# A change to a kernel

A Trainium2 kernel in raw Bass. Each change is traced through the code before it is run; then its result is given, and at the end why.

## The inputs

From the reference program:

~~~python
kernel_name = 'mk_vit_tower_cls_d1_tok_img4096_r4_869221'
~~~

The reference program's inputs, by name, type and shape:

~~~text
x: float32 [32, 128, 64, 2]
cls_tok: float32 [1, 1, 1024]
L0_tok_log_dt: float32 [128]
L0_tok_B: float32 [128, 64, 2]
L0_tok_inv_A_real: float32 [128, 64]
L0_tok_A_imag: float32 [128, 64]
L0_attn_Wq: float32 [1024, 1024]
L0_attn_Wk: float32 [256, 1024]
L0_attn_Wv: float32 [256, 1024]
L0_attn_Wo: float32 [1024, 1024]
L0_ffn_w: float32 [1024, 1024]
L0_ffn_b: float32 [1024]
~~~

## The kernel

This version passes the check below. Parts that the changes do not touch are left out, as marked.

~~~python
from contextlib import ExitStack
import math
import numpy as np
import concourse.bass as bass
from concourse import mybir
F32 = mybir.dt.float32
F32R = mybir.dt.float32r
BF16 = mybir.dt.bfloat16
I32 = mybir.dt.int32
ALU = mybir.AluOpType
ACT = mybir.ActivationFunctionType
AX = mybir.AxisListType
# ... lines 13 to 71 left out
def number(tile):
    return 2 * tile[0] + tile[1]
def exists(tile, count):
    return not isinstance(tile[0], int) or 0 <= number(tile) < count
def at_least(eng, sem, value):
    if isinstance(value, int) and value <= 0:
# ... lines 78 to 110 left out
def mix_stage(nc, x, log_dt, B, inv_A, A_im, consts, h_dram, pool_a, pool_b, cst, ident_b, half_c, rows_stored,
# ... lines 112 to 117 left out
    with ExitStack() as ctx:
# ... lines 119 to 282 left out
        def _(act):
            def copy_round(r):
# ... lines 285 to 287 left out
                if kind == "x":
                    nc.scalar.copy(c1[:, :, 4 * i:4 * i + 4].rearrange("p h c -> p c h"),
                                   bank[:].rearrange("p (c h) -> p c h", c=4)).then_inc(turned_out, 1)
                elif kind == "swap":
                    hs = NH // XR
                    nc.scalar.copy(c2[:, i * hs:(i + 1) * hs, :].rearrange("p h c -> p (h c)"),
                                   bank[:]).then_inc(turned_out, 1)
                else:
                    nc.scalar.copy(rates[:], bank[:, 0:2 * P].rearrange("p (q h) -> p q h", q=2)).then_inc(turned_out, 1)
# ... lines 297 to 324 left out
            for k in range(NCP):
                for half in range(2):
                    if k >= 1:
                        act.wait_ge(rows_stored[half], 16 * JB // 2 * k)
                    for i in range(PAIRS):
                        act.wait_ge(rows_ready, unit(k, half, i + 1))
                        nc.scalar.copy(ho[:, half, 2 * i:2 * i + 2, :],
# ... lines 332 to 453 left out
def attention_stage(nc, cls, h_dram, ctx_dram, tail_dram, ml_dram, v0_dram, pool_a, x_end_r, weights_r, cst, half_c, h_stored,
# ... lines 455 to 460 left out
    with ExitStack() as ctx:
# ... lines 462 to 555 left out
        def first(t):
            return isinstance(t[0], int) and number(t) == 0
        def last_rows(t):
            return isinstance(t[0], int) and number(t) == NB
# ... lines 560 to 570 left out
        with nc.Block() as block:
            @block.sync
            def _(sp):
                def load(t):
                    if not isinstance(t[0], int) or number(t) >= 2:
# ... lines 576 to 586 left out
                def body(t):
# ... lines 588 to 590 left out
                    if exists(shifted(t, 2), NB) and not (isinstance(t[0], int) and number(t) < 0):
                        load(shifted(t, 2))
                    if isinstance(t[0], int) and number(t) == 1:
# ... lines 594 to 623 left out
            def _(pool):
# ... lines 625 to 628 left out
                def rope_sum(t, blk):
                    cols = KV if blk == 0 else BK
                    rows = slice(0, NB if last_rows(t) else P)
                    pool.wait_ge(rot_ready, NBLK * number(t) + blk + 1)
                    if last_rows(t):
# ... lines 634 to 687 left out
            def _(pe):
                PARTS = ((xT_hi, x_end_hi, w_hi), (xT_hi, x_end_hi, w_lo), (xT_lo, x_end_lo, w_hi))
                def project(t, n0, n1):
                    for n in range(n0, n1):
# ... lines 692 to 695 left out
                        if r == 0:
# ... lines 697 to 699 left out
                            if blk == 0 and last_rows(t):
# ... lines 701 to 706 left out
                        lhs = end_part[:, e, :] if last_rows(t) else x_part[:, t[1], e, tok:tok + P]
# ... lines 708 to 835 left out
            def _(act):
                def store_k(t):
                    act.wait_ge(k_turned, number(t) + 1)
                    nc.scalar.copy(kT[:, t[1]], Y_BANK[:, 0:HALVES * P].rearrange("p (a k) -> p a k", a=HALVES)
                                   ).then_inc(k_stored, 1)
                def store_q(t, half):
                    act.wait_ge(q_turned, 2 * number(t) + half + 1)
                    nc.scalar.copy(qT[:, half], Y_BANK[:].rearrange("p (q k) -> p q k", q=GQ)).then_inc(q_stored, 1)
# ... lines 844 to 852 left out
                def split_x(n, r):
                    act.wait_ge(x_turned, 2 * number(n) + r + 1)
                    at_least(act, x_saved, number(n) - 1)
                    nc.scalar.copy(xT_hi[:, n[1], 4 * r:4 * r + 4, 1:WHOLE],
                                   Y_BANK[:].rearrange("p (c k) -> p c k", c=4)).then_inc(x_hi, 1)
                def store_p(b, g):
                    act.wait_ge(p_turned, STEPS * number(b) + g + 1)
                    at_least(act, weighed, 2 * number(b) + g // 4 - 1)
                    nc.scalar.copy(pT[:, g // 4, g % 4, :], PT_BANK[:]).then_inc(p_stored, 1)
                def context(b, half):
# ... lines 863 to 866 left out
                    nc.scalar.copy(ctxo[:, half, :], Y_BANK[:]).then_inc(ctx_ready, 1)
# ... lines 868 to 890 left out
                for r, (kind, i) in enumerate(ROUNDS):
                    act.wait_ge(turned, r + 1)
                    if kind == "x":
                        nc.scalar.copy(xT_hi[:, :, 4 * i:4 * i + 4, 0],
                                       ps[r % 4][:].rearrange("p (c k) -> p c k", c=4)[:, :, 0].unsqueeze(1)
                                       .to_broadcast([P, 2, 4])).then_inc(hi_done, 1)
                    else:
                        nc.scalar.copy(w_hi[:, i % EC, (i // EC) * BK:(i // EC + 1) * BK], ps[r % 4][:]
# ... lines 899 to 903 left out
            def _(v):
# ... lines 905 to 927 left out
                def rotate(t, blk):
# ... lines 929 to 932 left out
                    if last_rows(t):
# ... lines 934 to 949 left out
                def store_v(t):
                    bank = PROJ[t[1]]
                    if last_rows(t):
                        V.tensor_copy(v_end[0:NB], bank[0:NB, KV:2 * KV]).then_inc(v_stored, 1)
                        return
                    if not isinstance(t[0], int) or number(t) >= 2:
# ... lines 956 to 965 left out
                def row_maximum(b, g):
                    n = STEPS * number(b) + g
                    if g == 0 and (not isinstance(b[0], int) or number(b) >= 2):
# ... lines 969 to 1080 left out
def ffn_stage(nc, bias, h_dram, ctx_dram, tail_dram, scale_dram, out, pool_a, pool_b, wo_r, ctx_r, cst, ident_b, half_c,
              wo_in, w_in):
    NT = NB + 1
    HALVES = L // BK
    with ExitStack() as ctx:
# ... lines 1086 to 1115 left out
        ctx_loaded = [sem(f"ctx_loaded{i}") for i in range(2)]
# ... lines 1117 to 1119 left out
        cT_hi, cT_lo = ctx_r
# ... lines 1121 to 1136 left out
        def turned_ctx(n, r):
            return C_BANK[r][:] if last_rows(n) else ctx_in[:, n[1], r * BK:(r + 1) * BK]
        c_turned = sem("c_turned")
        c_hi = sem("c_hi")
        c_lo = sem("c_lo")
        out_proj = sem("out_proj")
# ... lines 1143 to 1160 left out
        def last_rows(t):
            return isinstance(t[0], int) and number(t) == NB
# ... lines 1163 to 1174 left out
        with nc.Block() as block:
            @block.sync
            def _(sp):
                def load_ctx(n):
                    if not isinstance(n[0], int) or number(n) >= 2:
                        sp.wait_ge(c_lo, 2 * number(n) - 2)
                    src = tail_dram if last_rows(n) else ctx_dram[bass.ds(number(n), 1)].rearrange("a t e -> (a t) e")
                    sp.dma_start(ctx_in[:, n[1], :], src).then_inc(ctx_loaded[n[1]], 16)
                def load_h(n):
                    if not isinstance(n[0], int) or number(n) >= 2:
# ... lines 1185 to 1187 left out
                def store(c):
                    sp.wait_ge(out_ready, number(c) + 1)
                    if last_rows(c):
# ... lines 1191 to 1197 left out
                def body(t):
                    if exists(shifted(t, 2), NT):
                        load_ctx(shifted(t, 2))
                    if exists(shifted(t, 1), NT) and not (isinstance(t[0], int) and number(t) < 0):
                        load_h(shifted(t, 1))
                    if exists(shifted(t, -2), NT):
# ... lines 1204 to 1210 left out
                sp.dma_start(ctx_in[:, 0, :], ctx_dram[0]).then_inc(ctx_loaded[0], 16)
# ... lines 1212 to 1214 left out
                for p in range(2):
                    sp.wait_ge(out_stored[p], 16 * ((NT + 1 - p) // 2 + (p == NB % 2)))
            @block.gpsimd
            def _(pool):
                def body(t):
                    u = number(t)
                    if exists(t, NT):
                        pool.wait_ge(var_ready, u + 1)
                        nc.gpsimd.tensor_tensor(rstd[:], ve[:], half_c[:], ALU.pow).then_inc(rstd_ready, 1)
                        if not isinstance(t[0], int) or u >= 2:
# ... lines 1225 to 1227 left out
                    if exists(c, NT):
# ... lines 1229 to 1235 left out
            def _(pe):
                PARTS = ((cT_hi, wo_hi), (cT_hi, wo_lo), (cT_lo, wo_hi))
                def project(t, half):
                    u = number(t)
                    if half == 0:
                        pe.wait_ge(c_hi, 2 * u + 2)
                        pe.wait_ge(c_lo, 2 * u + 2)
                    at_least(pe, resid, 2 * u + half - 1)
                    for e in range(EC):
                        for part, (c_part, w_part) in enumerate(PARTS):
                            mm = nc.tensor.matmul(O_BANK[half][:], c_part[:, t[1], e, :],
                                                  w_part[:, e, half * BK:(half + 1) * BK],
                                                  start=(e == 0 and part == 0), stop=(e == EC - 1 and part == 2))
                    mm.then_inc(out_proj, 1)
                def turn_last_rows(n, r):
                    pe.wait_ge(ctx_loaded[n[1]], 16 * (n[0] + 1))
                    for q in range(4):
                        mm = nc.tensor.transpose(C_BANK[r][:, q * P:(q + 1) * P],
                                                 ctx_in[:, n[1], (4 * r + q) * P:(4 * r + q + 1) * P], ident)
                    mm.then_inc(c_turned, 1)
                def turn_xq(c):
                    u = number(c)
                    pe.wait_ge(xq_ready, u + 1)
                    at_least(pe, xq_stored, u)
                    for q in range(EC):
                        mm = nc.tensor.transpose(psb[:, q * P:(q + 1) * P], xq[:, c[1], q * P:(q + 1) * P], ident_b[:])
                    mm.then_inc(xq_turned, 1)
                def dense_layer(c, half):
                    u = number(c)
                    if half == 0:
                        pe.wait_ge(xq_stored, u + 1)
                    at_least(pe, scaled, 2 * u + half - 1)
                    for e in range(EC):
                        mm = nc.tensor.matmul(Y_BANK[half][:], xqT[:, c[1], e, :], wq8[:, e, half * BK:(half + 1) * BK],
                                              start=(e == 0), stop=(e == EC - 1))
                    mm.then_inc(dense, 1)
                def turn_wo():
                    for r in range(WO_ROUNDS):
                        b, f = divmod(r, EC)
                        if f == 0:
                            pe.wait_ge(wo_in[b], 16)
                        if r >= 4:
                            pe.wait_ge(wo_hi_done, r - 3)
                            pe.wait_ge(wo_lo_done, r - 3)
                        for q in range(4):
                            mm = nc.tensor.transpose(ps[r % 4][:, q * P:(q + 1) * P],
                                                     won[:, 4 * b + q, f * P:(f + 1) * P], ident)
                        mm.then_inc(wo_turned, 1)
                    pe.wait_ge(wo_hi_done, WO_ROUNDS)
                    pe.wait_ge(wo_lo_done, WO_ROUNDS)
                def turn_w():
                    pe.wait_ge(quantised, EC)
                    for i in range(EC):
                        if i >= 2:
                            pe.wait_ge(w_stored[i % 2], i // 2)
                        for q in range(EC):
                            mm = nc.tensor.transpose(W_BANK[i % 2][:, q * P:(q + 1) * P],
                                                     wq[:, q, i * P:(i + 1) * P], ident_b[:])
                        mm.then_inc(w_turned, 1)
                    for bank in range(2):
                        pe.wait_ge(w_stored[bank], EC // 2)
                def body(t):
                    c, n = shifted(t, -1), shifted(t, 1)
                    first = isinstance(c[0], int) and number(c) == 0
                    if exists(t, NT):
                        project(t, 0)
                    if exists(c, NT) and not first:
                        turn_xq(c)
                    if exists(t, NT):
                        project(t, 1)
                    if first:
                        turn_w()
                        turn_xq(c)
                    if last_rows(n):
                        turn_last_rows(n, 0)
                        turn_last_rows(n, 1)
                    if exists(c, NT):
                        dense_layer(c, 0)
                        dense_layer(c, 1)
                turn_wo()
# ... lines 1316 to 1336 stand in the diff
                        nc.scalar.activation(wq[:, q, :], wn[:, q, :], ACT.Copy, bias=-MAGIC).then_inc(quantised, 1)
                    for i in range(0, EC, 2):
                        act.wait_ge(w_turned, i + 1)
                        nc.scalar.copy(wq8[:, i, :], W_BANK[0]).then_inc(w_stored[0], 1)
                for r in range(WO_ROUNDS):
                    b, f = divmod(r, EC)
                    act.wait_ge(wo_turned, r + 1)
                    nc.scalar.copy(wo_hi[:, f, b * BK:(b + 1) * BK], ps[r % 4][:]).then_inc(wo_hi_done, 1)
                iterations(act, body, store_w)
            @block.vector
            def _(v):
                V = nc.vector
                def residual(t, half):
                    u = number(t)
                    cols = slice(half * BK, (half + 1) * BK)
                    if half == 0:
                        v.wait_ge(h_loaded[t[1]], 16 * (t[0] + 1))
                        at_least(v, biased, u - 1)
                    v.wait_ge(out_proj, 2 * u + half + 1)
                    V.tensor_tensor(h1[:, t[1], cols], O_BANK[half][:], h_in[:, t[1], cols], ALU.add).then_inc(resid, 1)
                    v.wait_ge(resid, 2 * u + half + 1)
                    V.bn_stats(st[:, half, :], h1[:, t[1], cols]).then_inc(stats, 1)
                def variance(t):
                    u = number(t)
                    v.wait_ge(stats, 2 * u + 2)
                    V.memset(gate[:], 0.0)
                    V.bn_aggr(mv[:], st[:].rearrange("p a b -> p (a b)")).then_inc(aggr, 1)
                    v.wait_ge(aggr, u + 1)
                    V.tensor_scalar(ve[:], mv[:, 1:2], 1e-5, None, ALU.add).then_inc(var_ready, 1)
                def split_ctx(n, r):
                    v.wait_ge(c_hi, 2 * number(n) + r + 1)
                    V.tensor_tensor(cT_lo[:, n[1], 4 * r:4 * r + 4, :].rearrange("p c k -> p (c k)"), turned_ctx(n, r),
                                    cT_hi[:, n[1], 4 * r:4 * r + 4, :].rearrange("p c k -> p (c k)").bitcast(F32),
                                    ALU.subtract).then_inc(c_lo, 1)
                def quantise(t):
                    u = number(t)
                    v.wait_ge(rstd_ready, u + 1)
                    V.tensor_scalar(xn[:], h1[:, t[1], :], mv[:, 0:1], rstd[:], ALU.subtract, ALU.mult).then_inc(normed, 1)
                    v.wait_ge(normed, u + 1)
                    V.tensor_reduce(xm[:], xn[:], AX.X, ALU.max, apply_absolute_value=True).then_inc(max_ready, 1)
                    v.wait_ge(max_ready, u + 1)
                    V.tensor_scalar(xs[:, t[1], :], xm[:], 1.0 / 127.0, 1e-8, ALU.mult, ALU.max).then_inc(scale_ready, 1)
                    v.wait_ge(scale_ready, u + 1)
                    V.reciprocal(xi[:], xs[:, t[1], :]).then_inc(inverse_ready, 1)
                    v.wait_ge(inverse_ready, u + 1)
                    V.tensor_scalar(xr[:], xn[:], xi[:], MAGIC, ALU.mult, ALU.add).then_inc(rounded, 1)
                    v.wait_ge(rounded, u + 1)
                    at_least(v, xq_turned, u - 1)
                    V.tensor_scalar(xq[:, t[1], :], xr[:], -MAGIC, None, ALU.add).then_inc(xq_ready, 1)
                def scale_out(c, half):
                    u = number(c)
                    cols = slice(half * BK, (half + 1) * BK)
                    v.wait_ge(dense, 2 * u + half + 1)
                    at_least(v, out_ready, u - 1)
                    V.scalar_tensor_tensor(ya[:, c[1], cols], Y_BANK[half][:], xs[:, c[1], :], w_scale[:, cols],
                                           ALU.mult, ALU.mult).then_inc(scaled, 1)
                def body(t):
                    c, n = shifted(t, -1), shifted(t, 1)
                    if isinstance(t[0], int) and number(t) == 0:
# ... lines 1396 to 1406 stand in the diff
                        quantise(t)
                    if exists(c, NT):
                        scale_out(c, 0)
                        scale_out(c, 1)
                def store_w():
                    for i in range(1, EC, 2):
                        v.wait_ge(w_turned, i + 1)
                        V.tensor_copy(wq8[:, i, :], W_BANK[1]).then_inc(w_stored[1], 1)
                def w_scales():
                    v.wait_ge(w_in, 16)
                    V.tensor_reduce(wmax[:], wn[:], AX.X, ALU.max, apply_absolute_value=True).then_inc(wmax_ready, 1)
                    v.wait_ge(wmax_ready, 1)
                    V.tensor_scalar(wsc[:], wmax[:], 1.0 / 127.0, 1e-8, ALU.mult, ALU.max).then_inc(scales_ready, 1)
                    v.wait_ge(scales_ready, 1)
                    V.reciprocal(winv[:], wsc[:]).then_inc(winv_ready, 1)
                def quantise_w():
                    v.wait_ge(winv_ready, 1)
                    for q in range(EC):
                        V.tensor_scalar(wn[:, q, :], wn[:, q, :], winv[:, q:q + 1], MAGIC, ALU.mult, ALU.add
                                        ).then_inc(w_rounded, 1)
                    v.wait_ge(scales_in, 16)
                for r in range(WO_ROUNDS):
                    b, f = divmod(r, EC)
                    v.wait_ge(wo_hi_done, r + 1)
                    V.tensor_tensor(wo_lo[:, f, b * BK:(b + 1) * BK], ps[r % 4][:],
                                    wo_hi[:, f, b * BK:(b + 1) * BK].bitcast(F32), ALU.subtract).then_inc(wo_lo_done, 1)
                iterations(v, body, quantise_w)
def program(nc, x, cls_tok, log_dt, B, inv_A, A_im, Wq, Wk, Wv, Wo, w, bias, consts, out):
    h_dram = nc.dram_tensor("h_rows", (NB + 1, P, L), F32, kind="Internal").ap()
    ctx_dram = nc.dram_tensor("ctx_turned", (NB, P, L), F32, kind="Internal").ap()
    tail_dram = nc.dram_tensor("ctx_last_rows", (P, L), F32, kind="Internal").ap()
    ml_dram = nc.dram_tensor("softmax_last_rows", (NB, 2 * HEADS), F32, kind="Internal").ap()
    v0_dram = nc.dram_tensor("cls_value", (1, KV), F32, kind="Internal").ap()
    scale_dram = nc.dram_tensor("w_scales", (1, L), F32, kind="Internal").ap()
    with ExitStack() as ctx:
        pool_a, x_end_r, wo_r = shared_pool(
            nc, ctx, "pool_a", POOL_A,
            (("x_end_hi", (EC, P)), ("x_end_lo", (EC, P))),
            (("wo_hi", (EC, L)), ("wo_lo", (EC, L))))
        pool_b, weights_r, ctx_r = shared_pool(
            nc, ctx, "pool_b", POOL_B,
            (("w_hi", (EC, QKV)), ("w_lo", (EC, QKV))),
            (("cT_hi", (2, EC, P)), ("cT_lo", (2, EC, P))))
        qkv_in = [ctx.enter_context(nc.semaphore(f"qkv_in{i}")) for i in range(QKV // BK)]
        wo_in = [ctx.enter_context(nc.semaphore(f"wo_in{i}")) for i in range(L // BK)]
        w_in = ctx.enter_context(nc.semaphore("w_in"))
        cst = ctx.enter_context(nc.sbuf_tensor("cst", [P, C_ALL], F32))
        ident_b = ctx.enter_context(nc.sbuf_tensor("ident_b", [P, P], BF16))
        half_c = ctx.enter_context(nc.sbuf_tensor("half_c", [P, 1], F32))
        h_stored = [ctx.enter_context(nc.semaphore(f"h_stored{i}")) for i in range(2)]
        wqkv, = carve(pool_a, 0, (QKV // P, L))
        won, = carve(pool_b, WO_AT, (EC, L))
        wn, = carve(pool_b, W_AT, (EC, L))
        def load_qkv(sp):
            sp.dma_start(wqkv[:, 0:2, :], Wk.rearrange("(t p) e -> p t e", p=P)).then_inc(qkv_in[0], 16)
            sp.dma_start(wqkv[:, 2:4, :], Wv.rearrange("(t p) e -> p t e", p=P)).then_inc(qkv_in[0], 16)
            for b in range(1, QKV // BK):
                for j in range(4):
                    sp.dma_start(wqkv[DH * j:DH * (j + 1), 4 * b:4 * b + 4, :],
                                 Wq[(b - 1) * BK + j * P:(b - 1) * BK + (j + 1) * P, :]
                                 .rearrange("(q d) e -> d q e", d=DH)).then_inc(qkv_in[b], 16)
        def load_wo(sp):
            for b in range(L // BK):
                sp.dma_start(won[:, 4 * b:4 * b + 4, :],
                             Wo[b * BK:(b + 1) * BK, :].rearrange("(t p) f -> p t f", p=P)).then_inc(wo_in[b], 16)
        def load_w(sp):
            sp.dma_start(wn[:], w.rearrange("(t p) i -> p t i", p=P)).then_inc(w_in, 16)
        mix_stage(nc, x, log_dt, B, inv_A, A_im, consts, h_dram, pool_a[:, QKV // P * L:POOL_A], pool_b, cst, ident_b,
                  half_c, h_stored, load_qkv)
        attention_stage(nc, cls_tok, h_dram, ctx_dram, tail_dram, ml_dram, v0_dram, pool_a, x_end_r, weights_r, cst,
                        half_c, h_stored, qkv_in, load_wo, load_w)
        ffn_stage(nc, bias, h_dram, ctx_dram, tail_dram, scale_dram, out, pool_a, pool_b, wo_r, ctx_r, cst, ident_b, half_c,
                  wo_in, w_in)
_INS = ['x', 'cls_tok', 'L0_tok_log_dt', 'L0_tok_B', 'L0_tok_inv_A_real', 'L0_tok_A_imag', 'L0_attn_Wq',
        'L0_attn_Wk', 'L0_attn_Wv', 'L0_attn_Wo', 'L0_ffn_w', 'L0_ffn_b']
def kernel(**inputs):
    import concourse.bacc as bacc
    from concourse.bass_utils import run_bass_kernel_spmd as run
    nc = bacc.Bacc("TRN2", target_bir_lowering=False, num_devices=1)
    arrays, args = {}, []
# ... lines 1487 to 1495 left out
~~~

## The check

Each version is built for the chip and then run in the instruction-level simulator with its race detector on. The run must end, and the outputs must be finite and agree with the reference within bounds. A version can fail by a data race, a semaphore race, a deadlock, NaN or inf, wrong values, a read of memory that it has not written, or a refusal by the build. The simulator fills memory that was never written with NaN and refuses most reads of bytes that still belong to an earlier tile.

## Change 1, to the kernel above

~~~diff
--- before.py
+++ after.py
@@ -1316,21 +1316,25 @@
                 iterations(pe, body)
             @block.scalar
             def _(act):
+                def split_ctx(n):
+                    if not isinstance(n[0], int) or number(n) >= 2:
+                        act.wait_ge(out_proj, 2 * number(n) - 2)
+                    if not last_rows(n):
+                        act.wait_ge(ctx_loaded[n[1]], 16 * (n[0] + 1))
+                    for r in range(2):
+                        if last_rows(n):
+                            act.wait_ge(c_turned, r + 1)
+                        nc.scalar.copy(cT_hi[:, n[1], 4 * r:4 * r + 4, :].rearrange("p c k -> p (c k)"),
+                                       turned_ctx(n, r)).then_inc(c_hi, 1)
                 def body(t):
                     c, n = shifted(t, -1), shifted(t, 1)
+                    if exists(n, NT) and not last_rows(n):
+                        split_ctx(n)
                     if exists(c, NT):
                         act.wait_ge(xq_turned, number(c) + 1)
                         nc.scalar.copy(xqT[:, c[1], :, :].rearrange("p c k -> p (c k)"), psb[:]).then_inc(xq_stored, 1)
-                    if exists(n, NT):
-                        if not isinstance(n[0], int) or number(n) >= 2:
-                            act.wait_ge(out_proj, 2 * number(n) - 2)
-                        if not last_rows(n):
-                            act.wait_ge(ctx_loaded[n[1]], 16 * (n[0] + 1))
-                        for r in range(2):
-                            if last_rows(n):
-                                act.wait_ge(c_turned, r + 1)
-                            nc.scalar.copy(cT_hi[:, n[1], 4 * r:4 * r + 4, :].rearrange("p c k -> p (c k)"),
-                                           turned_ctx(n, r)).then_inc(c_hi, 1)
+                    if last_rows(n):
+                        split_ctx(n)
                 def store_w():
                     for q in range(EC):
                         act.wait_ge(w_rounded, q + 1)
@@ -1396,11 +1400,15 @@
                         w_scales()
                     if exists(t, NT):
                         residual(t, 0)
+                    if exists(n, NT) and not last_rows(n):
+                        split_ctx(n, 0)
+                        split_ctx(n, 1)
+                    if exists(t, NT):
                         residual(t, 1)
                         variance(t)
                     if isinstance(c[0], int) and number(c) == 0:
                         store_w()
-                    if exists(n, NT):
+                    if last_rows(n):
                         split_ctx(n, 0)
                         split_ctx(n, 1)
                     if exists(t, NT):
~~~

### Trace

1. The diff, hunk by hunk.
   - ACT: the inline block becomes `split_ctx(n)`, with the same waits on `out_proj`, `ctx_loaded` and `c_turned` and the same increment of `c_hi`. For ordinary tiles it moves ahead of the `xqT` copy (`xq_turned`, `psb`, `xq_stored`); for the last rows it stays behind.
   - DVE: for ordinary `n`, the two `split_ctx` calls (wait `c_hi`, write `cT_lo`, increment `c_lo`) move from behind `store_w()` to between `residual(t, 0)` and `residual(t, 1)`. For the last rows they stay behind `store_w()`.
   - Shapes, banks and operands are unchanged.

2. Does the guard rewrite lose or repeat a tile? The old guard was `exists(n, NT)`. The new pair is `exists(n, NT) and not last_rows(n)`, then `last_rows(n)`. Since `NT = NB + 1`, n = NB exists, so the two parts cover the old set once each. With a symbolic `n[0]`, `last_rows` is False and `exists` is True, so the early form runs. `n` is bound at the top of both bodies. Nothing is lost.

3. Is the earlier ACT write of `cT_hi[:, n[1]]` safe against its old readers? At tile t, n = t+1 and the slot was last used by tile t-1. `act.wait_ge(out_proj, 2 * number(n) - 2)` asks for 2t, which is both halves of `project(t-1)`. The matmul group's last instruction carries the increment, and the Trainium skill's TensorE page states that matmuls complete in program order, so PE's reads are over. DVE's read of that `cT_hi` slot ended before PE passed `pe.wait_ge(c_lo, 2 * u + 2)`. The wait moved along with the copy, so that holds.

4. Is the earlier DVE write of `cT_lo[:, n[1]]` safe? It follows `v.wait_ge(c_hi, 2 * number(n) + r + 1)`, which ACT raises only after `out_proj` reached 2t. `project(t-1)`, the last reader of the slot, has ended. For n = 0 and n = 1 the slots have no earlier ffn tile. Closed.

5. Steady state, t = 10. ACT waits for `out_proj` ≥ 20 and `ctx_loaded` of tile 11, then raises `c_hi` to 24, then waits for `xq_turned` ≥ 10. PE runs `project(10, 0)`, `turn_xq(9)` (needing `xq_ready` ≥ 10 from DVE body(9)), `project(10, 1)`, `dense_layer(9, ...)`. DVE runs `residual(10, 0)`, then both splits at `c_hi` 23 and 24, then `residual(10, 1)`. ACT's split needs only `project(9, 1)`, and SP's load of tile 11 needs `c_lo` ≥ 20, raised in DVE body(8) and body(9) for tiles 9 and 10 or earlier. No ring appears here.

6. The first trips differ, because of the weight work: `turn_w()` on PE, `store_w` as a hook on ACT (`iterations(act, body, store_w)`), and `store_w()` inside DVE's body when `number(c) == 0`, so at t = 1. Where does the hook run? The body of `iterations` is left out, but printed waits pin it down.
   - DVE uses the same helper with `quantise_w`, which starts with `v.wait_ge(winv_ready, 1)`. That is raised by `w_scales()`, called from the vector body at `number(t) == 0`. A hook ahead of body(0) would stall the passing kernel.
   - ACT's body(1) has c = 0 and waits for `xq_turned` ≥ 1. PE raises that in `turn_xq(c)`, after `turn_w()`, which starts with `pe.wait_ge(quantised, EC)`. `quantised` is raised only by ACT's `store_w`. A hook after body(1) would also have stalled the passing kernel.
   So the hook lies between body(0) and body(1).

7. What is each engine's order around t = 1?
   - ACT: hook `store_w`, that is, EC activations, then `for i in range(0, EC, 2)` with `act.wait_ge(w_turned, i + 1)`; only then body(1), starting with `split_ctx(2)`.
   - DVE: hook `quantise_w`; body(1): `residual(1, 0)`, `split_ctx(2, 0)`, `split_ctx(2, 1)`, `residual(1, 1)`, `variance(1)`, `store_w()`.
   - PE body(1): `project(1, 0)`, `project(1, 1)`, `turn_w()`, `turn_xq(0)`.
   Tile 2 is not the last-rows tile: the code provides symbolic middle trips with `number(t) >= 2`, so NB exceeds 2, and the early branch is taken.

8. Can DVE reach `store_w()`? `split_ctx(2, 0)` waits for `c_hi` ≥ 2·2 + 0 + 1 = 5. Tiles 0 and 1 raise `c_hi` to 4, in ACT bodies -1 and 0. The fifth increment is in ACT body(1), behind the hook. So DVE needs ACT to finish the hook.

9. Can ACT finish the hook without DVE's `store_w()`? L covers two halves of BK = 512 columns (four 128-column blocks each, as in `4 * r + q`), so EC = 8. PE `turn_w`:
   - i = 0: fills `W_BANK[0]`, `w_turned` 1.
   - i = 1: fills `W_BANK[1]`, `w_turned` 2.
   - i = 2: `pe.wait_ge(w_stored[0], 1)`, met by ACT's copy of i = 0; `w_turned` 3.
   - i = 3: `pe.wait_ge(w_stored[i % 2], i // 2)` is `w_stored[1]` ≥ 1. Its only raiser is DVE's `V.tensor_copy(wq8[:, i, :], W_BANK[1])` in `store_w()`.
   ACT copies i = 0 and i = 2, then waits at i = 4 for `w_turned` ≥ 5. PE stands at 3.

10. The ring is closed: ACT's hook waits for `w_turned` 5 from PE; PE waits for `w_stored[1]` 1 from DVE; DVE waits for `c_hi` 5 from ACT, after its hook. Before the change DVE ran `store_w()` ahead of `split_ctx(2, ...)`, which kept the ring open. The ACT reordering alone would not make it.

11. Remaining places. The last-rows path keeps its order behind the `xqT` copy and PE's `turn_last_rows`, and is never reached. No racing access was found before t = 1.

12. Weighing: the ring in step 10 depends on no timing, only on in-order engine streams and fixed counts. The forecast is a deadlock among ACT, PE and DVE in the second tile of the ffn stage, with `w_turned` at 3, `w_stored[1]` at 0 and `c_hi` at 4.

Verdict before the run: it deadlocks (chance of passing: 3 in 100).

### Result

The version deadlocked.

~~~text
DeadlockException: Deadlock detected!
simulate(): machine quiescent with 56 timeline(s) still parked — deadlock:
  core 0 I-5662: parked on SemWait { wait: SyncWait { sync_type: semaphore, id: 211, ant_name: Some("ffn_var_ready"), wait_mode: sem_ge_imm, wait_value: Some(2), wait_reg: None }, receive_overhead_ns: 35 }
  core 0 I-5969: parked on SemWait { wait: SyncWait { sync_type: semaphore, id: 199, ant_name: Some("ffn_w_stored1"), wait_mode: sem_ge_imm, wait_value: Some(1), wait_reg: None }, receive_overhead_ns: 29 }
~~~

## Trying a fix

Steps 9 and 10 found this ring. `ffn_w_stored1` at least 1 is PE's parked wait in `turn_w`; `ffn_var_ready` at least 2 is Pool's, starved by DVE stopping ahead of `variance(1)`. The repair runs DVE's `store_w()` ahead of `split_ctx(2, 0)`, keeping both early splits.

~~~diff
--- before.py
+++ after.py
@@ -1401,4 +1401,6 @@
                     if exists(t, NT):
                         residual(t, 0)
+                    if isinstance(c[0], int) and number(c) == 0:
+                        store_w()
                     if exists(n, NT) and not last_rows(n):
                         split_ctx(n, 0)
@@ -1407,6 +1409,4 @@
                         residual(t, 1)
                         variance(t)
-                    if isinstance(c[0], int) and number(c) == 0:
-                        store_w()
                     if last_rows(n):
                         split_ctx(n, 0)
~~~

`project(1, 1)` needs only `resid` 2, from tile 0, so PE reaches `turn_w()` without `residual(1, 1)`. DVE then raises `w_stored[1]`, ACT's hook ends, and `c_hi` reaches 5. The main new risk is `store_w()` now preceding `residual(1, 1)`: a left-out alias of `W_BANK` or `wq8` could matter. PE and ACT already touched both without waiting for that residual, so the risk is small. Later trips have no printed ring. Chance of passing: 91 in 100.

The patched version passed the check.

The pass confirms that the ring is open, and the patch cures it; the patched version was not run on a chip. In the second trip `residual(1, 1)` and `variance(1)` give up their place ahead of `store_w()`; by the printed waits, a place in front of `residual(1, 0)` would also open the ring (not run). "PE and ACT already touched both" is false: of the two banks ACT read only `W_BANK[0]`, though it did write `wq8`, and PE read `wq8` only after `pe.wait_ge(w_stored[bank], EC // 2)`, behind that residual.

## Why change 1 failed

The deciding rule comes from the code: each engine executes its waits in program order, and these counts are fixed, so a wait placed ahead of an increment that it depends on through other engines never ends. The passing kernel was protected by `store_w()` standing before `split_ctx`. A chip would hang as well (not run); the Trainium skill's page on debugging hangs lists unsatisfiable semaphore waits as a cause.

The trace in hindsight. The forecast was right; steps 8 to 10 decided it.

Step 5 has one false count: "raised in DVE body(8) and body(9) for tiles 9 and 10 or earlier". `c_lo` ≥ 20 is complete once tiles 0 to 9 are split, the last of them in body(8); body(9) splits tile 10 and takes it to 22. The verdict does not depend on it.

Step 6 inferred the hook's place from printed waits because `iterations` is left out; the result agrees with it. Step 7's claim that tile 2 is an ordinary tile, and EC = 8 in step 9, were likewise inferred. The patched version passed, so no second fault showed behind the ring.

To carry over. When a blocking wait is moved ahead of other work on an engine, run the special first and last trips by hand as well as the steady state: check that no increment now behind the wait is needed, directly or through other engines, to satisfy it.
